# A change to a kernel

A Trainium2 kernel in Tile. Each change is traced through the code before it is run; then its result is given, and at the end why.

## The inputs

From the reference program:

~~~python
kernel_name = 'mk_sandwich_d1_jaxref_r8_cf1b76'
~~~

The reference program's inputs, by name, type and shape:

~~~text
L0_attn_x: float32 [16, 256, 256]
L0_attn_W_Q: float32 [16, 256, 128]
L0_attn_W_K: float32 [16, 256, 128]
L0_attn_W_V: float32 [16, 256, 128]
L0_attn_W_O: float32 [16, 128, 256]
L0_attn_b_Q: float32 [16, 128]
L0_attn_b_K: float32 [16, 128]
L0_attn_b_V: float32 [16, 128]
L0_attn_b_O: float32 [256]
L0_ffn_gate_W_packed: int32 [2048, 128]
L0_ffn_gate_scales: float32 [2048, 8]
L0_ffn_up_W_packed: int32 [2048, 128]
L0_ffn_up_scales: float32 [2048, 8]
L0_ffn_down_W_packed: int32 [256, 1024]
L0_ffn_down_scales: float32 [256, 64]
~~~

## The kernel

This version passes the check below.

~~~python
import math
from collections import deque
from contextlib import ExitStack
import concourse.bass as bass
import concourse.tile as tile
from concourse import mybir
from concourse._compat import with_exitstack
from concourse.masks import make_identity
F32 = mybir.dt.float32
F32R = mybir.dt.float32r
I32 = mybir.dt.int32
AF = mybir.ActivationFunctionType
ALU = mybir.AluOpType
B, S, D, H, E, FF = 16, 256, 256, 16, 128, 2048
P = 128
NT = B * S
TB = 512
NBLK = NT // TB
NG = 8
BIG = 1.0e30
EPS = 1e-5
@with_exitstack
def kernel_body(
    ctx: ExitStack,
    tc: tile.TileContext,
    x: bass.AP,
    wq: bass.AP,
    wk: bass.AP,
    wv: bass.AP,
    wo: bass.AP,
    bq: bass.AP,
    bk: bass.AP,
    bv: bass.AP,
    bo: bass.AP,
    gp: bass.AP,
    gs: bass.AP,
    up: bass.AP,
    us: bass.AP,
    dp: bass.AP,
    ds: bass.AP,
    out: bass.AP,
):
    nc = tc.nc
    qscale = -1.0 / math.sqrt(E)
    const = ctx.enter_context(tc.tile_pool(name="const", bufs=1))
    res = ctx.enter_context(tc.tile_pool(name="res", bufs=1))
    wp = ctx.enter_context(tc.tile_pool(name="w", bufs=2))
    work = ctx.enter_context(tc.tile_pool(name="work", bufs=2))
    small = ctx.enter_context(tc.tile_pool(name="small", bufs=4))
    dram = ctx.enter_context(tc.tile_pool(name="dram", bufs=1, space=bass.MemoryType.DRAM))
    ps = ctx.enter_context(tc.tile_pool(name="ps", bufs=1, space=bass.MemoryType.PSUM))
    def f(ap):
        return ap.bitcast(F32)
    ident = const.tile([P, P], F32, name="ident")
    make_identity(nc, ident)
    mask = const.tile([P, 2 * P], F32, name="mask")
    nc.gpsimd.memset(mask, 0.0)
    nc.gpsimd.affine_select(
        out=mask[:, P:], in_=mask[:, P:], pattern=[[-1, P]],
        compare_op=ALU.is_ge, fill=BIG, base=0, channel_multiplier=1,
    )
    mhalf = const.tile([P, 4], F32, name="mhalf")
    nc.gpsimd.memset(mhalf, -0.5)
    bqk = const.tile([P, 3, H], F32, name="bqk")
    nc.sync.dma_start(bqk[:, 0, :], bq)
    nc.sync.dma_start(bqk[:, 1, :], bk)
    nc.sync.dma_start(bqk[:, 2, :], bv)
    bqs = const.tile([P, H], F32, name="bqs")
    nc.vector.tensor_scalar_mul(bqs, bqk[:, 0, :], qscale)
    bob = const.tile([P, D], F32, name="bob")
    nc.sync.dma_start(bob, bo.unsqueeze(0).to_broadcast([P, D]))
    x1d = dram.tile([NT, D], F32, name="x1d")
    xT = {}
    xT2 = set()
    acc = {}
    urgent, idle = deque(), deque()
    turn = [0]
    def step(jobs):
        while jobs:
            try:
                next(jobs[0])
                return
            except StopIteration:
                jobs.popleft()
    def tick(every=2):
        turn[0] += 1
        step(urgent)
        if turn[0] % every == 0:
            step(idle)
    def finish(jobs):
        while jobs:
            step(jobs)
    def half(t, b, hf):
        r = b * TB + hf * S
        return t[r : r + S, :].rearrange("(t p) d -> p t d", p=P)
    def ln_stats(src):
        n = src.shape[1]
        st = small.tile([P, 2, 6], F32, tag="st", name="st")
        mv = small.tile([P, 2, 2], F32, tag="mv", name="mv")
        rs = small.tile([P, 2], F32, tag="rs", name="rs")
        for t in range(n):
            nc.vector.bn_stats(st[:, t, :], src[:, t, :])
        for t in range(n):
            nc.vector.bn_aggr(mv[:, t, :], st[:, t, :])
        nc.gpsimd.tensor_scalar(rs[:, :n], mv[:, :n, 1], EPS, 1.0, ALU.add, ALU.mult)
        nc.gpsimd.tensor_tensor(rs[:, :n], rs[:, :n], mhalf[:, :n], ALU.pow)
        return mv, rs
    def ln_apply(dst, src, mv, rs, strided=False):
        for t in range(src.shape[1]):
            i = src[:, t, :]
            o = dst[:, t, :]
            if strided:
                i = i.rearrange("p (h two) -> p two h", two=2)
                o = o.rearrange("p (two h) -> p two h", two=2)
            nc.vector.tensor_scalar(
                o, i, mv[:, t, 0:1], rs[:, t : t + 1], ALU.subtract, ALU.mult
            )
    def to_xT(b, hf, xn):
        tp = ps.tile([P, 2, S], F32, tag="tpa", name="tpx")
        for kt in range(2):
            for t in range(2):
                nc.tensor.transpose(
                    tp[:, kt, t * P : (t + 1) * P], xn[:, t, kt * P : (kt + 1) * P], ident
                )
        if hf == 0:
            xT[b] = res.tile([P, 2, 2, TB], F32R, tag=f"xT{b}", name=f"xT{b}")
        cols = slice(hf * S, (hf + 1) * S)
        hi, lo = xT[b][:, 0, :, cols], xT[b][:, 1, :, cols]
        nc.scalar.copy(hi, tp)
        nc.vector.tensor_tensor(lo, tp, f(hi), ALU.subtract)
    def ln1(b):
        for hf in range(2):
            xs = work.tile([P, 2, D], F32, tag="xs", name="xs", bufs=3)
            nc.sync.dma_start(xs, half(x, b, hf))
            mv, rs = ln_stats(xs)
            yield
            yield
            xn = work.tile([P, 2, D], F32, tag="xn", name="xn")
            ln_apply(xn, xs, mv, rs)
            yield
            to_xT(b, hf, xn)
            yield
    W = {}
    RAW = {}
    def w_load(g, n):
        src = {"q": wq, "k": wk, "v": wv, "o": wo}[n]
        raw = work.tile([P, 512], F32, tag="raw", name=f"raw{n}", bufs=4)
        nc.sync.dma_start(raw, src[g])
        RAW[g, n] = raw
    def w_split(g, n):
        raw = RAW.pop((g, n))
        w = wp.tile([P, 2, 512], F32R, tag=f"w{n}", name=f"w{n}", bufs=2)
        c = qscale if n == "q" else 1.0
        nc.scalar.activation(w[:, 0], raw, AF.Copy, scale=c)
        nc.vector.scalar_tensor_tensor(w[:, 1], raw, c, f(w[:, 0]), ALU.mult, ALU.subtract)
        W[n, g] = w.rearrange("p s (k c) -> p s k c", k=2)
    PASSES = ((0, 0), (0, 1), (1, 0))
    def mm3(o, terms, start=True, stop=True):
        n = 3 * len(terms)
        i = 0
        for lhs, rhs in terms:
            for a, c in PASSES:
                nc.tensor.matmul(o, lhs(a), rhs(c), start=start and i == 0, stop=stop and i == n - 1)
                i += 1
    Q, K, V, PR, PT, Z, SC = {}, {}, {}, {}, {}, {}, {}
    def st_qk(u):
        g, b, j = u
        h = 2 * g + j
        xt = xT[b]
        cols = slice(j * E, (j + 1) * E)
        pk = ps.tile([P, TB], F32, tag="pj", name="pk", bufs=3)
        mm3(pk, [(lambda a, kt=kt: W["k", g][:, a, kt, cols], lambda c, kt=kt: xt[:, c, kt, :]) for kt in range(2)])
        kh = work.tile([P, TB], F32R, tag="kh", name="kh")
        kl = work.tile([P, TB], F32R, tag="kl", name="kl")
        kr = work.tile([P, 2, P], F32, tag="kr", name="kr")
        bias = bqk[:, 1, h : h + 1]
        nc.scalar.activation(kh, pk, AF.Identity, bias=bias)
        nc.scalar.activation(kr, pk.rearrange("p (a c) -> p a c", a=2)[:, :, 0:P], AF.Identity, bias=bias)
        nc.vector.scalar_tensor_tensor(kl, pk, bias, f(kh), ALU.add, ALU.subtract)
        K[u] = (kh, kl, kr)
        pq = ps.tile([P, TB], F32, tag="pj", name="pq", bufs=3)
        mm3(pq, [(lambda a, kt=kt: W["q", g][:, a, kt, cols], lambda c, kt=kt: xt[:, c, kt, :]) for kt in range(2)])
        qh = work.tile([P, 2, P], F32R, tag="qh", name="qh")
        ql = work.tile([P, 2, P], F32R, tag="ql", name="ql")
        qr = work.tile([P, 2, P], F32, tag="qr", name="qr")
        bias = bqs[:, h : h + 1]
        pq2 = pq.rearrange("p (a c) -> p a c", a=2)
        nc.scalar.activation(qh, pq2[:, :, P:], AF.Identity, bias=bias)
        nc.scalar.activation(qr, pq2[:, :, 0:P], AF.Identity, bias=bias)
        nc.vector.scalar_tensor_tensor(ql, pq2[:, :, P:], bias, f(qh), ALU.add, ALU.subtract)
        Q[u] = (qh, ql, qr)
    def st_v(g, b, hf):
        xt = xT[b]
        pv = ps.tile([P, 2, 2 * E], F32, tag="pj", name="pv", bufs=3)
        for bi in range(2):
            tok = slice(bi * S + hf * P, bi * S + hf * P + P)
            mm3(pv[:, bi, :], [(lambda a, kt=kt: xt[:, a, kt, tok], lambda c, kt=kt: W["v", g][:, c, kt, :]) for kt in range(2)])
        if hf == 0:
            vh = work.tile([P, 2, 2 * E], F32R, tag="vh", name="vh")
            vl = work.tile([P, 2, 2 * E], F32R, tag="vl", name="vl")
            nc.scalar.copy(vh, pv)
            nc.vector.tensor_tensor(vl, pv, f(vh), ALU.subtract)
            V[g, b] = [vh, vl, None]
        else:
            vr = work.tile([P, 2, 2 * E], F32, tag="vr", name="vr")
            nc.vector.tensor_copy(vr, pv)
            V[g, b][2] = vr
    def st_s(u):
        qh, ql, qr = Q.pop(u)
        kh, kl, kr = K.pop(u)
        pr = work.tile([P, 2, 3, P], F32, tag="pr", name="pr")
        mn = small.tile([P, 2, 2], F32, tag="mn", name="mn")
        sm = small.tile([P, 2, 2], F32, tag="sm", name="sm")
        rc = small.tile([P, 2, 2], F32, tag="rc", name="rc")
        for bi in range(2):
            sc = ps.tile([P, 3 * P], F32, tag="sc", name="sc", bufs=2)
            ks = slice(bi * S, (bi + 1) * S)
            nc.tensor.matmul(sc[:, 0:P], qr[:, bi, :], kr[:, bi, :], start=True, stop=True)
            mm3(sc[:, P:], [(lambda a: (qh, ql)[a][:, bi, :], lambda c: (kh, kl)[c][:, ks])])
            for q, cs in ((0, slice(0, P)), (1, slice(P, 3 * P))):
                nc.vector.tensor_tensor_reduce(
                    sc[:, cs], sc[:, cs], mask[:, 2 * P - (cs.stop - cs.start) :], scale=1.0, scalar=3.0e38,
                    op0=ALU.add, op1=ALU.min, accum_out=mn[:, bi, q : q + 1],
                )
            prf = pr[:, bi].rearrange("p a c -> p (a c)")
            for q, cs in ((0, slice(0, P)), (1, slice(P, 3 * P))):
                nc.scalar.activation(
                    prf[:, cs], sc[:, cs], AF.Exp, bias=mn[:, bi, q : q + 1], scale=-1.0,
                    accum_out=sm[:, bi, q : q + 1],
                )
            nc.vector.reciprocal(rc[:, bi, :], sm[:, bi, :])
            for q, cs in ((0, slice(0, P)), (1, slice(P, 3 * P))):
                nc.gpsimd.tensor_scalar(
                    prf[:, cs], prf[:, cs], rc[:, bi, q : q + 1], 1.0, ALU.mult, ALU.mult
                )
        PR[u] = pr
    def st_t(u):
        pr = PR.pop(u)
        ta = ps.tile([P, 2, S], F32, tag="tpa", name="ta")
        tb = ps.tile([P, 2, P], F32, tag="tpb", name="tb")
        for bi in range(2):
            for c in range(2):
                nc.tensor.transpose(ta[:, bi, c * P : (c + 1) * P], pr[:, bi, c, :], ident)
        for bi in range(2):
            nc.tensor.transpose(tb[:, bi, :], pr[:, bi, 2, :], ident)
        ph = work.tile([P, 2, S], F32R, tag="ph", name="ph")
        pl = work.tile([P, 2, S], F32R, tag="pl", name="pl")
        pt = work.tile([P, 2, P], F32, tag="pt", name="pt")
        nc.scalar.copy(ph, ta)
        nc.vector.tensor_tensor(pl, ta, f(ph), ALU.subtract)
        nc.scalar.copy(pt, tb)
        PT[u] = (ph, pl, pt)
    def st_z(u):
        g, b, j = u
        ph, pl, pt = PT.pop(u)
        vh, vl, vr = V[g, b]
        e = slice(j * E, (j + 1) * E)
        pz = ps.tile([P, TB], F32, tag="pz", name="pz")
        for bi in range(2):
            o = pz[:, bi * S : (bi + 1) * S]
            mm3(o, [(lambda a: (vh, vl)[a][:, bi, e], lambda c: (ph, pl)[c][:, bi, :])], stop=False)
            nc.tensor.matmul(o[:, P:], vr[:, bi, e], pt[:, bi, :], start=False, stop=True)
        zh = work.tile([P, TB], F32R, tag="zh", name="zh", bufs=3)
        zl = work.tile([P, TB], F32R, tag="zl", name="zl", bufs=3)
        bias = bqk[:, 2, 2 * g + j : 2 * g + j + 1]
        nc.scalar.activation(zh, pz, AF.Identity, bias=bias)
        nc.vector.scalar_tensor_tensor(zl, pz, bias, f(zh), ALU.add, ALU.subtract)
        Z[u] = (zh, zl)
    def st_o(g, b, half):
        z = [Z[g, b, j] for j in range(2)]
        po = ps.tile([P, 2, D], F32, tag="pj", name="po", bufs=3)
        for t in range(2):
            tok = slice((2 * half + t) * P, (2 * half + t + 1) * P)
            mm3(po[:, t, :], [(lambda a, j=j: z[j][a][:, tok], lambda c, j=j: W["o", g][:, c, j, :]) for j in range(2)])
        if half == 0 and g == 0:
            acc[b] = res.tile([P, 4, D], F32, tag=f"acc{b}", name=f"acc{b}")
        a = acc[b][:, 2 * half : 2 * half + 2, :]
        nc.vector.tensor_tensor(a, po, bob.unsqueeze(1).to_broadcast([P, 2, D]) if g == 0 else a, ALU.add)
        if half == 1:
            for j in range(2):
                del Z[g, b, j]
            if g == NG - 1:
                urgent.append(mid(b))
    def mid(b):
        for hf in range(2):
            a = acc[b][:, 2 * hf : 2 * hf + 2, :]
            xs = work.tile([P, 2, D], F32, tag="xs", name="xs", bufs=3)
            nc.sync.dma_start(xs, half(x, b, hf))
            mv, rs = ln_stats(a)
            yield
            yield
            ln_apply(a, a, mv, rs)
            nc.gpsimd.tensor_tensor(xs, xs, a, ALU.add)
            nc.sync.dma_start(half(x1d, b, hf), xs)
            yield
            yield
            mv, rs = ln_stats(xs)
            yield
            yield
            xn = work.tile([P, 2, D], F32, tag="xn", name="xn")
            ln_apply(xn, xs, mv, rs, strided=True)
            yield
            to_xT(b, hf, xn)
            yield
        xT2.add(b)
    FW = {}
    FSRC = {"g": (gp, gs, "wq", 2), "u": (up, us, "wk", 2), "d": (dp, ds, "wo", 2)}
    def f_prep(g, n):
        psrc, ssrc, tag, bufs = FSRC[n]
        c = work.tile([P, 2, 256], I32, tag="raw", name="codes", bufs=4)
        pk = work.tile([P, 256], I32, tag="raw", name="packed", bufs=4)
        sc = work.tile([P, 256], F32, tag="vh", name="scales")
        nc.sync.dma_start(pk, psrc[g])
        nc.sync.dma_start(sc, ssrc[g].unsqueeze(1).to_broadcast([8, 16, 256]))
        nc.vector.tensor_scalar(c[:, 0, :], pk, 15, None, ALU.bitwise_and)
        nc.vector.tensor_scalar(c[:, 1, :], pk, 4, 15, ALU.arith_shift_right, ALU.bitwise_and)
        yield
        sg = work.tile([P, 2, 256], F32, tag="vl", name="sg")
        nc.vector.tensor_scalar(sg, c, 8.0, -2.0, ALU.is_ge, ALU.mult)
        nc.vector.tensor_scalar(c, c, 7, None, ALU.bitwise_and)
        yield
        v = work.tile([P, 2, 256], F32, tag="vr", name="v")
        t = work.tile([P, 2, 256], F32, tag="raw", name="t", bufs=4)
        nc.vector.tensor_scalar(t, c, 4.0, 0.5, ALU.max, ALU.mult)
        nc.vector.scalar_tensor_tensor(v, c, 0.5, t, ALU.mult, ALU.add)
        yield
        nc.vector.tensor_scalar(t, c, 6.0, 8.0, ALU.max, ALU.subtract)
        nc.gpsimd.tensor_tensor(v, v, t, ALU.add)
        yield
        nc.vector.scalar_tensor_tensor(v, sg, 1.0, v, ALU.add, ALU.mult)
        nc.gpsimd.tensor_tensor(v, v, sc.unsqueeze(1).to_broadcast([P, 2, 256]), ALU.mult)
        yield
        w = wp.tile([P, 2, 2, 256], F32R, tag=tag, name=f"w{n}", bufs=bufs)
        nc.scalar.copy(w[:, 0], v)
        yield
        nc.gpsimd.tensor_tensor(w[:, 1], v, f(w[:, 0]), ALU.subtract)
        FW[n, g] = w
        yield
    I = {}
    def st_gu(g, b, c):
        xt = xT[b]
        cols = slice(c * P, (c + 1) * P)
        pg = ps.tile([P, TB], F32, tag="pj", name="pg", bufs=3)
        mm3(pg, [(lambda a, kt=kt: FW["g", g][:, a, kt, cols], lambda s, kt=kt: xt[:, s, kt, :]) for kt in range(2)])
        pu = ps.tile([P, TB], F32, tag="sc", name="pu", bufs=2)
        mm3(pu, [(lambda a, kt=kt: FW["u", g][:, a, kt, cols], lambda s, kt=kt: xt[:, s, kt, :]) for kt in range(2)])
        ge = work.tile([P, TB], F32, tag="kh", name="ge")
        nc.scalar.activation(ge, pg, AF.Gelu_apprx_tanh)
        it = work.tile([P, TB], F32, tag="kl", name="it")
        nc.vector.tensor_tensor(it, pu, ge, ALU.mult)
        th, tl, bufs = (("zh", "zl", 3), ("ph", "pl", 2))[c]
        ih = work.tile([P, TB], F32R, tag=th, name="ih", bufs=bufs)
        il = work.tile([P, TB], F32R, tag=tl, name="il", bufs=bufs)
        nc.scalar.copy(ih, it)
        nc.vector.tensor_tensor(il, it, f(ih), ALU.subtract)
        I[g, b, c] = (ih, il)
    def st_d(g, b, half):
        i = [I[g, b, c] for c in range(2)]
        po = ps.tile([P, 2, D], F32, tag=("tpb", "pz")[half], name="pd")
        for t in range(2):
            tok = slice((2 * half + t) * P, (2 * half + t + 1) * P)
            mm3(po[:, t, :], [(lambda a, c=c: i[c][a][:, tok], lambda s, c=c: FW["d", g][:, s, c, :]) for c in range(2)])
        if half == 0 and g == 0:
            acc[b] = res.tile([P, 4, D], F32, tag=f"acc{b}", name=f"facc{b}")
        a = acc[b][:, 2 * half : 2 * half + 2, :]
        if g == 0:
            nc.vector.tensor_copy(a, po)
        else:
            nc.vector.tensor_tensor(a, po, a, ALU.add)
        if half == 1 and g == NG - 1:
            urgent.append(end(b))
    def end(b):
        for hf in range(2):
            a = acc[b][:, 2 * hf : 2 * hf + 2, :]
            xs = work.tile([P, 2, D], F32, tag="xs", name="x1", bufs=3)
            nc.sync.dma_start(xs, half(x1d, b, hf))
            mv, rs = ln_stats(a)
            yield
            yield
            ln_apply(a, a, mv, rs)
            nc.gpsimd.tensor_tensor(xs, xs, a, ALU.add)
            nc.sync.dma_start(half(out, b, hf), xs)
            yield
    units = [(g, b, j) for g in range(NG) for b in range(NBLK) for j in range(2)]
    N = len(units)
    pairs = [(g, b) for g in range(NG) for b in range(NBLK)]
    def split(g, n):
        w_split(g, n)
        yield
    for n in "kqvo":
        w_load(0, n)
    urgent.append(ln1(0))
    finish(urgent)
    for n in "kqvo":
        w_split(0, n)
    urgent.append(ln1(1))
    for i in range(-2, N + 1):
        p = i // 2
        if i % 2 == 0 and 0 <= p < len(pairs):
            g, b = pairs[p]
            if g == 0 and b + 2 < NBLK:
                urgent.append(ln1(b + 2))
            if g + 1 < NG:
                if b == 0:
                    for n in "kqvo":
                        w_load(g + 1, n)
                if 2 <= b < 6:
                    idle.append(split(g + 1, "kqvo"[b - 2]))
            elif b < 3:
                idle.append(f_prep(0, "gud"[b]))
        if i + 1 >= 0 and i + 1 < N:
            st_s(units[i + 1])
            tick()
        odd = i % 2 == 1
        fills = [None, None]
        if not odd and p - 1 >= 0:
            fills = [lambda hf=hf: st_o(*pairs[p - 1], hf) for hf in range(2)]
        if odd and p + 1 < len(pairs):
            fills = [lambda hf=hf: st_v(*pairs[p + 1], hf) for hf in range(2)]
        if fills[0]:
            fills[0]()
            tick()
        if 0 <= i < N:
            st_z(units[i])
            tick()
        if i + 2 < N:
            st_qk(units[i + 2])
            tick()
            tick()
        if fills[1]:
            fills[1]()
            tick()
        if i + 1 >= 0 and i + 1 < N:
            st_t(units[i + 1])
            tick()
    finish(idle)
    for i in range(len(pairs) + 1):
        if i < len(pairs):
            g, b = pairs[i]
            if b == 0:
                finish(idle)
            if g + 1 < NG and b < 3:
                idle.append(f_prep(g + 1, "gud"[b]))
            while b not in xT2:
                step(urgent)
            st_gu(g, b, 0)
            tick(1)
        if i > 0:
            st_d(*pairs[i - 1], 0)
            tick(1)
        if i < len(pairs):
            st_gu(g, b, 1)
            tick(1)
        if i > 0:
            st_d(*pairs[i - 1], 1)
            tick(1)
    finish(urgent)
_OUTS = [((NT, D), "float32")]
def kernel(**inputs):
    import numpy as np
    import concourse.bacc as bacc
    from concourse.bass_utils import run_bass_kernel_spmd
    a = {n.removeprefix("L0_"): np.asarray(v) for n, v in inputs.items()}
    def heads(w):
        return w.reshape(NG, 2, 2, P, E).transpose(0, 3, 2, 1, 4).reshape(NG, P, 512)
    def rows(w):
        return w.reshape(NG, P, 2, P).transpose(0, 3, 2, 1).reshape(NG, P, 256)
    def row_scales(s):
        return s.reshape(NG, P, 2, 8).transpose(0, 3, 2, 1).reshape(NG, 8, 256)
    laid = {
        "x": a["attn_x"].reshape(NT, D),
        "wq": heads(a["attn_W_Q"]),
        "wk": heads(a["attn_W_K"]),
        "wv": heads(a["attn_W_V"]),
        "wo": a["attn_W_O"].reshape(NG, 2, E, D).transpose(0, 2, 1, 3).reshape(NG, P, 512),
        "bq": a["attn_b_Q"].T,
        "bk": a["attn_b_K"].T,
        "bv": a["attn_b_V"].T,
        "bo": a["attn_b_O"],
        "gp": rows(a["ffn_gate_W_packed"]),
        "gs": row_scales(a["ffn_gate_scales"]),
        "up": rows(a["ffn_up_W_packed"]),
        "us": row_scales(a["ffn_up_scales"]),
        "dp": a["ffn_down_W_packed"].reshape(D, NG, P).transpose(1, 2, 0),
        "ds": a["ffn_down_scales"].reshape(D, NG, 8).transpose(1, 2, 0),
    }
    nc = bacc.Bacc("TRN2", target_bir_lowering=False, num_devices=1)
    arrays, args = {}, []
    for name, v in laid.items():
        v = np.ascontiguousarray(v)
        arrays[f"in_{name}"] = v
        args.append(nc.dram_tensor(f"in_{name}", v.shape, mybir.dt.from_np(v.dtype), kind="ExternalInput").ap())
    for i, (shape, dtype) in enumerate(_OUTS):
        dt = mybir.dt.from_np(np.dtype(dtype))
        args.append(nc.dram_tensor(f"out_{i}", shape, dt, kind="ExternalOutput").ap())
    with tile.TileContext(nc) as tc:
        kernel_body(tc, *args)
    r = run_bass_kernel_spmd(nc, [arrays], core_ids=[0])
    return r.results[0]["out_0"].reshape(B, S, D)
~~~

## The check

Each version is built for the chip and then run in the instruction-level simulator with its race detector on. The run must end, and the outputs must be finite and agree with the reference within bounds. A version can fail by a data race, a semaphore race, a deadlock, NaN or inf, wrong values, a read of memory that it has not written, or a refusal by the build. The simulator fills memory that was never written with NaN and refuses most reads of bytes that still belong to an earlier tile. Tile gives a tile its slot at its first write; tiles of one tag take their slots in the order in which the code first writes them, while other ready work may be reordered; a deadlock over slots is found when the kernel is built.

## Change 1, to the kernel above

~~~diff
--- before.py
+++ after.py
@@ -46,7 +46,7 @@
     res = ctx.enter_context(tc.tile_pool(name="res", bufs=1))
     wp = ctx.enter_context(tc.tile_pool(name="w", bufs=2))
     work = ctx.enter_context(tc.tile_pool(name="work", bufs=2))
-    small = ctx.enter_context(tc.tile_pool(name="small", bufs=4))
+    small = ctx.enter_context(tc.tile_pool(name="small", bufs=3))
     dram = ctx.enter_context(tc.tile_pool(name="dram", bufs=1, space=bass.MemoryType.DRAM))
     ps = ctx.enter_context(tc.tile_pool(name="ps", bufs=1, space=bass.MemoryType.PSUM))
     def f(ap):
@@ -62,16 +62,11 @@
     mhalf = const.tile([P, 4], F32, name="mhalf")
     nc.gpsimd.memset(mhalf, -0.5)
     bqk = const.tile([P, 3, H], F32, name="bqk")
-    nc.sync.dma_start(bqk[:, 0, :], bq)
-    nc.sync.dma_start(bqk[:, 1, :], bk)
-    nc.sync.dma_start(bqk[:, 2, :], bv)
     bqs = const.tile([P, H], F32, name="bqs")
-    nc.vector.tensor_scalar_mul(bqs, bqk[:, 0, :], qscale)
     bob = const.tile([P, D], F32, name="bob")
-    nc.sync.dma_start(bob, bo.unsqueeze(0).to_broadcast([P, D]))
     x1d = dram.tile([NT, D], F32, name="x1d")
     xT = {}
-    xT2 = set()
+    xT1, xT2 = set(), set()
     acc = {}
     urgent, idle = deque(), deque()
     turn = [0]
@@ -93,30 +88,30 @@
     def half(t, b, hf):
         r = b * TB + hf * S
         return t[r : r + S, :].rearrange("(t p) d -> p t d", p=P)
-    def ln_stats(src):
-        n = src.shape[1]
-        st = small.tile([P, 2, 6], F32, tag="st", name="st")
-        mv = small.tile([P, 2, 2], F32, tag="mv", name="mv")
-        rs = small.tile([P, 2], F32, tag="rs", name="rs")
+    def ln_stats(srcs):
+        n = len(srcs)
+        st = small.tile([P, 4, 6], F32, tag="st", name="st")
+        mv = small.tile([P, 4, 2], F32, tag="mv", name="mv")
+        rs = small.tile([P, 4], F32, tag="rs", name="rs")
         for t in range(n):
-            nc.vector.bn_stats(st[:, t, :], src[:, t, :])
+            nc.vector.bn_stats(st[:, t, :], srcs[t])
         for t in range(n):
             nc.vector.bn_aggr(mv[:, t, :], st[:, t, :])
         nc.gpsimd.tensor_scalar(rs[:, :n], mv[:, :n, 1], EPS, 1.0, ALU.add, ALU.mult)
         nc.gpsimd.tensor_tensor(rs[:, :n], rs[:, :n], mhalf[:, :n], ALU.pow)
         return mv, rs
-    def ln_apply(dst, src, mv, rs, strided=False):
-        for t in range(src.shape[1]):
-            i = src[:, t, :]
-            o = dst[:, t, :]
-            if strided:
-                i = i.rearrange("p (h two) -> p two h", two=2)
-                o = o.rearrange("p (two h) -> p two h", two=2)
-            nc.vector.tensor_scalar(
-                o, i, mv[:, t, 0:1], rs[:, t : t + 1], ALU.subtract, ALU.mult
-            )
+    def pairs_of_h(ap, out):
+        return ap.rearrange("p (two h) -> p two h" if out else "p (h two) -> p two h", two=2)
+    def ln_apply(dst, src, mv, rs, t):
+        nc.vector.tensor_scalar(dst, src, mv[:, t, 0:1], rs[:, t : t + 1], ALU.subtract, ALU.mult)
+    def ln_shift(mv, rs, n):
+        nb = small.tile([P, 4], F32, tag="nb", name="nb")
+        nc.vector.scalar_tensor_tensor(nb[:, :n], mv[:, :n, 0], -1.0, rs[:, :n], ALU.mult, ALU.mult)
+        return nb
+    def ln_apply_act(dst, src, nb, rs, t):
+        nc.scalar.activation(dst, src, AF.Identity, bias=nb[:, t : t + 1], scale=rs[:, t : t + 1])
     def to_xT(b, hf, xn):
-        tp = ps.tile([P, 2, S], F32, tag="tpa", name="tpx")
+        tp = ps.tile([P, 2, S], F32, tag="tpb", name="tpx")
         for kt in range(2):
             for t in range(2):
                 nc.tensor.transpose(
@@ -128,18 +123,28 @@
         hi, lo = xT[b][:, 0, :, cols], xT[b][:, 1, :, cols]
         nc.scalar.copy(hi, tp)
         nc.vector.tensor_tensor(lo, tp, f(hi), ALU.subtract)
+    def x_load(src, b, hf):
+        xs = work.tile([P, 2, D], F32, tag="xs", name="xs", bufs=4)
+        nc.sync.dma_start(xs, half(src, b, hf))
+        return xs
     def ln1(b):
+        xs = [x_load(x, b, hf) for hf in range(2)]
+        yield
+        yield
+        yield
+        mv, rs = ln_stats([xs[hf][:, t, :] for hf in range(2) for t in range(2)])
+        yield
+        yield
+        yield
         for hf in range(2):
-            xs = work.tile([P, 2, D], F32, tag="xs", name="xs", bufs=3)
-            nc.sync.dma_start(xs, half(x, b, hf))
-            mv, rs = ln_stats(xs)
-            yield
-            yield
             xn = work.tile([P, 2, D], F32, tag="xn", name="xn")
-            ln_apply(xn, xs, mv, rs)
+            for t in range(2):
+                ln_apply(xn[:, t, :], xs[hf][:, t, :], mv, rs, 2 * hf + t)
+            yield
             yield
             to_xT(b, hf, xn)
             yield
+        xT1.add(b)
     W = {}
     RAW = {}
     def w_load(g, n):
@@ -203,7 +208,7 @@
             V[g, b] = [vh, vl, None]
         else:
             vr = work.tile([P, 2, 2 * E], F32, tag="vr", name="vr")
-            nc.vector.tensor_copy(vr, pv)
+            nc.scalar.copy(vr, pv)
             V[g, b][2] = vr
     def st_s(u):
         qh, ql, qr = Q.pop(u)
@@ -282,57 +287,75 @@
             if g == NG - 1:
                 urgent.append(mid(b))
     def mid(b):
+        a = [acc[b][:, t, :] for t in range(4)]
+        xs = [x_load(x, b, hf) for hf in range(2)]
+        xt = [xs[t // 2][:, t % 2, :] for t in range(4)]
+        mv, rs = ln_stats(a)
+        yield
+        yield
+        yield
+        nb = ln_shift(mv, rs, 4)
         for hf in range(2):
-            a = acc[b][:, 2 * hf : 2 * hf + 2, :]
-            xs = work.tile([P, 2, D], F32, tag="xs", name="xs", bufs=3)
-            nc.sync.dma_start(xs, half(x, b, hf))
-            mv, rs = ln_stats(a)
-            yield
-            yield
-            ln_apply(a, a, mv, rs)
-            nc.gpsimd.tensor_tensor(xs, xs, a, ALU.add)
-            nc.sync.dma_start(half(x1d, b, hf), xs)
-            yield
-            yield
-            mv, rs = ln_stats(xs)
-            yield
-            yield
+            for t in range(2 * hf, 2 * hf + 2):
+                ln_apply_act(a[t], a[t], nb, rs, t)
+            yield
+            nc.gpsimd.tensor_tensor(xs[hf], xs[hf], acc[b][:, 2 * hf : 2 * hf + 2, :], ALU.add)
+            nc.sync.dma_start(half(x1d, b, hf), xs[hf])
+            yield
+        yield
+        mv, rs = ln_stats(xt)
+        yield
+        yield
+        yield
+        nb = ln_shift(mv, rs, 4)
+        for hf in range(2):
             xn = work.tile([P, 2, D], F32, tag="xn", name="xn")
-            ln_apply(xn, xs, mv, rs, strided=True)
+            for t in range(2):
+                ln_apply_act(
+                    pairs_of_h(xn[:, t, :], True), pairs_of_h(xt[2 * hf + t], False), nb, rs, 2 * hf + t
+                )
+            yield
             yield
             to_xT(b, hf, xn)
             yield
         xT2.add(b)
     FW = {}
-    FSRC = {"g": (gp, gs, "wq", 2), "u": (up, us, "wk", 2), "d": (dp, ds, "wo", 2)}
-    def f_prep(g, n):
-        psrc, ssrc, tag, bufs = FSRC[n]
-        c = work.tile([P, 2, 256], I32, tag="raw", name="codes", bufs=4)
-        pk = work.tile([P, 256], I32, tag="raw", name="packed", bufs=4)
-        sc = work.tile([P, 256], F32, tag="vh", name="scales")
+    FV = {}
+    FSRC = {"g": (gp, gs, "wq"), "u": (up, us, "wk"), "d": (dp, ds, "wo")}
+    def f_decode(g, n):
+        psrc, ssrc, _ = FSRC[n]
+        tags = ("xn", "xs", "xs", "xs") if g == 0 else ("pr", "vh", "vl", "vr")
+        bufs = 4 if g == 0 else 2
+        ld = work.tile([P, 2, 256], F32, tag=tags[0], name="ld")
+        pk, sc = ld[:, 0, :].bitcast(I32), ld[:, 1, :]
         nc.sync.dma_start(pk, psrc[g])
         nc.sync.dma_start(sc, ssrc[g].unsqueeze(1).to_broadcast([8, 16, 256]))
+        yield
+        yield
+        c = work.tile([P, 2, 256], I32, tag=tags[1], name="codes", bufs=bufs)
+        sg = work.tile([P, 2, 256], F32, tag=tags[2], name="sg", bufs=bufs)
+        t = work.tile([P, 2, 256], F32, tag=tags[3], name="t", bufs=bufs)
+        v = work.tile([P, 2, 256], F32, tag="raw", name="v", bufs=4)
         nc.vector.tensor_scalar(c[:, 0, :], pk, 15, None, ALU.bitwise_and)
         nc.vector.tensor_scalar(c[:, 1, :], pk, 4, 15, ALU.arith_shift_right, ALU.bitwise_and)
-        yield
-        sg = work.tile([P, 2, 256], F32, tag="vl", name="sg")
         nc.vector.tensor_scalar(sg, c, 8.0, -2.0, ALU.is_ge, ALU.mult)
+        yield
         nc.vector.tensor_scalar(c, c, 7, None, ALU.bitwise_and)
-        yield
-        v = work.tile([P, 2, 256], F32, tag="vr", name="v")
-        t = work.tile([P, 2, 256], F32, tag="raw", name="t", bufs=4)
         nc.vector.tensor_scalar(t, c, 4.0, 0.5, ALU.max, ALU.mult)
+        yield
         nc.vector.scalar_tensor_tensor(v, c, 0.5, t, ALU.mult, ALU.add)
-        yield
         nc.vector.tensor_scalar(t, c, 6.0, 8.0, ALU.max, ALU.subtract)
         nc.gpsimd.tensor_tensor(v, v, t, ALU.add)
         yield
+        yield
         nc.vector.scalar_tensor_tensor(v, sg, 1.0, v, ALU.add, ALU.mult)
         nc.gpsimd.tensor_tensor(v, v, sc.unsqueeze(1).to_broadcast([P, 2, 256]), ALU.mult)
-        yield
-        w = wp.tile([P, 2, 2, 256], F32R, tag=tag, name=f"w{n}", bufs=bufs)
+        FV[n, g] = v
+        yield
+    def f_split(g, n):
+        v = FV.pop((n, g))
+        w = wp.tile([P, 2, 2, 256], F32R, tag=FSRC[n][2], name=f"w{n}", bufs=2)
         nc.scalar.copy(w[:, 0], v)
-        yield
         nc.gpsimd.tensor_tensor(w[:, 1], v, f(w[:, 0]), ALU.subtract)
         FW[n, g] = w
         yield
@@ -354,42 +377,59 @@
         nc.scalar.copy(ih, it)
         nc.vector.tensor_tensor(il, it, f(ih), ALU.subtract)
         I[g, b, c] = (ih, il)
+    PD = deque(["tpb", "pz", "tpa"])
     def st_d(g, b, half):
         i = [I[g, b, c] for c in range(2)]
-        po = ps.tile([P, 2, D], F32, tag=("tpb", "pz")[half], name="pd")
-        for t in range(2):
-            tok = slice((2 * half + t) * P, (2 * half + t + 1) * P)
-            mm3(po[:, t, :], [(lambda a, c=c: i[c][a][:, tok], lambda s, c=c: FW["d", g][:, s, c, :]) for c in range(2)])
+        last = g == NG - 1
+        PD.rotate(-1)
+        po = ps.tile([P, 2, D], F32, tag=PD[0], name="pd")
         if half == 0 and g == 0:
             acc[b] = res.tile([P, 4, D], F32, tag=f"acc{b}", name=f"facc{b}")
-        a = acc[b][:, 2 * half : 2 * half + 2, :]
-        if g == 0:
-            nc.vector.tensor_copy(a, po)
-        else:
-            nc.vector.tensor_tensor(a, po, a, ALU.add)
-        if half == 1 and g == NG - 1:
-            urgent.append(end(b))
-    def end(b):
-        for hf in range(2):
-            a = acc[b][:, 2 * hf : 2 * hf + 2, :]
-            xs = work.tile([P, 2, D], F32, tag="xs", name="x1", bufs=3)
-            nc.sync.dma_start(xs, half(x1d, b, hf))
-            mv, rs = ln_stats(a)
-            yield
-            yield
-            ln_apply(a, a, mv, rs)
-            nc.gpsimd.tensor_tensor(xs, xs, a, ALU.add)
-            nc.sync.dma_start(half(out, b, hf), xs)
-            yield
+        each = 1 if last and b == NBLK - 1 else 2
+        for t in range(2):
+            n = 2 * half + t
+            tok = slice(n * P, (n + 1) * P)
+            mm3(po[:, t, :], [(lambda a, c=c: i[c][a][:, tok], lambda s, c=c: FW["d", g][:, s, c, :]) for c in range(2)])
+            if (t + 1) % each == 0:
+                a = acc[b][:, n + 1 - each : n + 1, :]
+                p = po[:, t + 1 - each : t + 1, :]
+                if g == 0:
+                    nc.vector.tensor_copy(a, p)
+                else:
+                    nc.vector.tensor_tensor(a, p, a, ALU.add)
+                if last:
+                    urgent.append(end(b, n + 1 - each, each))
+    def end(b, first, n):
+        r = b * TB + first * P
+        rows = [y[r : r + n * P, :].rearrange("(t p) d -> p t d", p=P) for y in (x1d, out)]
+        a = acc[b][:, first : first + n, :]
+        xs = work.tile([P, 2, D], F32, tag="xs", name="x1", bufs=4)[:, :n, :]
+        nc.sync.dma_start(xs, rows[0])
+        mv, rs = ln_stats([a[:, t, :] for t in range(n)])
+        yield
+        yield
+        nb = ln_shift(mv, rs, n)
+        for t in range(n):
+            ln_apply_act(a[:, t, :], a[:, t, :], nb, rs, t)
+        (nc.vector if b == NBLK - 1 else nc.gpsimd).tensor_tensor(xs, xs, a, ALU.add)
+        nc.sync.dma_start(rows[1], xs)
+        yield
     units = [(g, b, j) for g in range(NG) for b in range(NBLK) for j in range(2)]
     N = len(units)
     pairs = [(g, b) for g in range(NG) for b in range(NBLK)]
     def split(g, n):
         w_split(g, n)
         yield
+    first = ln1(0)
+    next(first)
     for n in "kqvo":
         w_load(0, n)
-    urgent.append(ln1(0))
+    nc.sync.dma_start(bqk[:, 0, :], bq)
+    nc.sync.dma_start(bqk[:, 1, :], bk)
+    nc.sync.dma_start(bqk[:, 2, :], bv)
+    nc.vector.tensor_scalar_mul(bqs, bqk[:, 0, :], qscale)
+    nc.sync.dma_start(bob, bo.unsqueeze(0).to_broadcast([P, D]))
+    urgent.append(first)
     finish(urgent)
     for n in "kqvo":
         w_split(0, n)
@@ -404,10 +444,12 @@
                 if b == 0:
                     for n in "kqvo":
                         w_load(g + 1, n)
-                if 2 <= b < 6:
-                    idle.append(split(g + 1, "kqvo"[b - 2]))
+                if 1 <= b < 3:
+                    idle.extend(split(g + 1, n) for n in ("kq", "vo")[b - 1])
+                if g == NG - 2 and 3 <= b < 6:
+                    idle.append(f_decode(0, "gud"[b - 3]))
             elif b < 3:
-                idle.append(f_prep(0, "gud"[b]))
+                idle.append(f_split(0, "gud"[b]))
         if i + 1 >= 0 and i + 1 < N:
             st_s(units[i + 1])
             tick()
@@ -424,6 +466,8 @@
             st_z(units[i])
             tick()
         if i + 2 < N:
+            while units[i + 2][1] not in xT1:
+                step(urgent)
             st_qk(units[i + 2])
             tick()
             tick()
@@ -435,24 +479,24 @@
             tick()
     finish(idle)
     for i in range(len(pairs) + 1):
-        if i < len(pairs):
+        now = i < len(pairs)
+        stages = []
+        if now:
             g, b = pairs[i]
             if b == 0:
                 finish(idle)
             if g + 1 < NG and b < 3:
-                idle.append(f_prep(g + 1, "gud"[b]))
+                idle.append(f_decode(g + 1, "gud"[b]))
+                idle.append(f_split(g + 1, "gud"[b]))
             while b not in xT2:
                 step(urgent)
-            st_gu(g, b, 0)
-            tick(1)
+            stages.extend((st_gu, (g, b, c)) for c in range(2))
         if i > 0:
-            st_d(*pairs[i - 1], 0)
-            tick(1)
-        if i < len(pairs):
-            st_gu(g, b, 1)
-            tick(1)
-        if i > 0:
-            st_d(*pairs[i - 1], 1)
+            stages.extend((st_d, (*pairs[i - 1], hf)) for hf in range(2))
+        if 0 < i < len(pairs) - 1:
+            stages = [stages[n] for n in (0, 2, 1, 3)]
+        for st, args in stages:
+            st(*args)
             tick(1)
     finish(urgent)
 _OUTS = [((NT, D), "float32")]
~~~

### Trace

1. The hunks, in order.
   - `small` goes from 4 to 3 bufs.
   - The bias DMAs and the `bqs` scaling move below; `xT1` is new.
   - `ln_stats` takes up to four slices. `ln_shift` (tag `nb`) and `ln_apply_act` (ScalarE) are new.
   - `to_xT` moves from PSUM tag `tpa` to `tpb`. `x_load` uses tag `xs` with 4 bufs. `ln1` is reshaped.
   - `vr` is copied by ScalarE.
   - `mid` handles both halves together and keeps two `xs` tiles.
   - `f_prep` becomes `f_decode` (tags `xn`/`xs`, or `pr`/`vh`/`vl`/`vr`, plus `raw`) and `f_split`.
   - `st_d` rotates `PD` over three banks. `end` works on 1 or 2 row tiles.
   - Start-up order, idle scheduling, the `xT1` guard and the FFN stage order change.

2. SBUF space, per partition.
   - `res`: 8 x 8192 + 8 x 4096 = 98304. `wp`: 4 tags x 2 x 4096 = 32768.
   - `work`: xs 8192, xn 4096, raw 8192, kh+kl 8192, kr 2048, qh+ql+qr 6144, vh+vl+vr 12288, pr 6144, ph+pl 8192, pt 2048, zh+zl 12288, together 77824.
   - `const`, padded to 32 bytes: 512+1024+32+192+64+1024 = 2848.
   - `small`: (96 + 6 x 32) x 3 = 864.
   - The total is 212608. The Trainium skill's SBUF page gives 224 KiB less 16 KiB of descriptor scratch, about 208 KiB. It fits by about 200 bytes, a thin margin: a few extra builder constants would fit, much more would not.

3. PSUM: pj 3, sc 2, tpa 1, tpb 1, pz 1 make 8 banks. `tpx` raises `tpb` to 2048 bytes, still one bank. After `PD.rotate(-1)` the tags run pz, tpa, tpb, all existing ones. Each user fills its tile and reads it inside one call, so no one-slot bank is held across a yield.

4. Are the moved biases written before use? `bqk` is filled by three DMAs, and then `tensor_scalar_mul(bqs, bqk[:, 0, :], qscale)` runs. All of this precedes `finish(urgent)` and the first `st_qk` at i=-2. `bob` is first read in `st_o` at i=2. Closed.

5. `ln1` and its guard. `next(first)` emits two `xs` loads, and `finish` exhausts the generator, so `xT1` = {0}. `ln1(1)` is queued before the loop. At i=0 `ln1(2)` joins it, and `st_qk(units[2])` needs b=1; the guard steps `ln1(1)` to StopIteration, which runs `xT1.add(1)`. Can the guard spin on an empty queue? At i=2p, b=p+1 was queued one pair earlier or before the loop, so no. `st_v(pairs[p+1])` runs at i=2p+1, after the guard at i=2p, so its `xT[b]` is complete. For g>0 every b is present.

6. `ln_stats` with n=4: `st` is [P,4,6], `mv` [P,4,2], `rs` [P,4], and `mhalf` is 4 wide. The index `2 * hf + t` matches the list order. `ln_shift` gives (mean x -1) x rs, so Identity(rs*x + nb) = (x - mean)*rs. The ScalarE page of the Trainium skill allows scale and bias as [128,1] pointers, so the operands are legal. The strided form reads `p (h two) -> p two h` and writes contiguous halves, the same permutation as before.

7. `mid`: the first step loads two `xs` tiles and takes statistics of acc. Later acc is normalised in place, `xs[hf]` gets acc added, and the sum is stored to x1d. `xt` views the same tiles, so the second statistics read the sums. Only the head of `urgent` is advanced, so one mid holds 2 of 4 `xs` slots and at most 2 generations of mv/rs in 3 slots. The new `xT{b}` tile waits for the old readers; those are all emitted before `st_o(7,b,1)` queues the mid.

8. Can `f_decode(0)` with three `xs` tiles meet a mid with two, making five in four slots? The decodes are queued at g=6, b=3,4,5. A decode has 7 yields. An iteration has 7 ticks, half of them stepping idle, so a pair gives about 7 idle steps. The third decode ends near (6,6) or (6,7). The first mid is queued by `st_o(7,0,1)` at pair (7,1). They never overlap, and `ln1` ended during g=0. Successive decodes are FIFO and release all three first. Closed.

9. `raw`: four weight loads at (6,0) are consumed by splits queued at b=1,2, ahead of the decodes. The three `v` tiles then wait in 4 slots until `f_split` at g=7, and `w_load` is skipped there. In the FFN each decode is followed at once by its split, so one `v` lives.

10. Weight slots: `f_split(0,"g")` at (7,0) reuses wq of g=6. Its last `st_qk` came at i+2 before, already emitted. wo at (7,2) reuses g=6's, last read at (7,0). In the FFN, split "d" for g+1 is queued at b=2, after `st_d(g-1,7)` ran at b=0. `finish(idle)` at b=0 makes FW ready.

11. `ld`: both halves are DMA-written, `pk` with int32 data through a bitcast and `sc` with 128 x 256 values from [8,16,256]. They keep the element order. `ld` stays held to the last multiply, and its tag has 2 bufs with one decode alive. For g≥1, `pr`/`vh`/`vl`/`vr` have no attention user left.

12. Stage order. For the middle trips it is gu0, d0, gu1, d1: `ph` holds pairs i and i-1, two slots, and i-2 was last read by d1 one trip earlier. At i=63 it is gu0, gu1, d0, d1: `ph` again two, `zh` two of three. At i=64 only d stages run. No tile needs a slot whose last reader is emitted later.

13. `st_d` with each=1: b=7, g=7 reads po[:,0] before the t=1 matmuls start in the same bank. Tile orders same-bank engines. The new `start` clears bits and not data, by the PSUM page of the Trainium skill, and group 0 has ended. `end(b, n + 1 - each, each)` gives firsts 0,2 with n=2, or 0..3 with n=1; the rows from b*TB + first*P cover out exactly once. x1d for b was stored by mid before.

14. Forecast: every new slot lifetime and index closed. The riskiest new access is `f_decode(0)` in the `xs` slots; it closes on `g == NG - 2 and 3 <= b < 6`, well ahead of the first mid. The remaining doubt is the thin SBUF margin of about 200 bytes. A pass is expected.

Verdict before the run: it passes the check (chance of passing: 86 in 100).

### Result

The version passed the check.

## Why change 1 passed

A near version deadlocked:

~~~text
DeadlockException: Deadlock detected!
Tile xn_15406 (needed by I-15407, InstActivation from kernel.py::112) is waiting for a slot of tag 'xn' (without tag= or offset=, a tile's tag is its name) of pool 'work' (bufs=2); all of that tag's slots are held by ld_15190, ld_15387.
Tile t_15245 (needed by I-15268, InstTensorScalarPtr from kernel.py::341) is waiting for a slot of tag 'xs' of pool 'work' (bufs=4); all of that tag's slots are held by codes_15243, sg_15244, xs_15137, xs_15139.
If the tiles on a line above must be live at the same time, raise bufs= for their tag or give some of them another tag.
  line 535, in kernel: with tile.TileContext(nc) as tc:
~~~

From that version to this one:

~~~diff
--- before.py
+++ after.py
@@ -67,5 +67,5 @@
     x1d = dram.tile([NT, D], F32, name="x1d")
     xT = {}
-    xT2 = set()
+    xT1, xT2 = set(), set()
     acc = {}
     urgent, idle = deque(), deque()
@@ -145,4 +145,5 @@
             to_xT(b, hf, xn)
             yield
+        xT1.add(b)
     W = {}
     RAW = {}
@@ -324,5 +325,7 @@
     def f_decode(g, n):
         psrc, ssrc, _ = FSRC[n]
-        ld = work.tile([P, 2, 256], F32, tag="xn", name="ld")
+        tags = ("xn", "xs", "xs", "xs") if g == 0 else ("pr", "vh", "vl", "vr")
+        bufs = 4 if g == 0 else 2
+        ld = work.tile([P, 2, 256], F32, tag=tags[0], name="ld")
         pk, sc = ld[:, 0, :].bitcast(I32), ld[:, 1, :]
         nc.sync.dma_start(pk, psrc[g])
@@ -330,7 +333,7 @@
         yield
         yield
-        c = work.tile([P, 2, 256], I32, tag="xs", name="codes", bufs=4)
-        sg = work.tile([P, 2, 256], F32, tag="xs", name="sg", bufs=4)
-        t = work.tile([P, 2, 256], F32, tag="xs", name="t", bufs=4)
+        c = work.tile([P, 2, 256], I32, tag=tags[1], name="codes", bufs=bufs)
+        sg = work.tile([P, 2, 256], F32, tag=tags[2], name="sg", bufs=bufs)
+        t = work.tile([P, 2, 256], F32, tag=tags[3], name="t", bufs=bufs)
         v = work.tile([P, 2, 256], F32, tag="raw", name="v", bufs=4)
         nc.vector.tensor_scalar(c[:, 0, :], pk, 15, None, ALU.bitwise_and)
@@ -464,4 +467,6 @@
             tick()
         if i + 2 < N:
+            while units[i + 2][1] not in xT1:
+                step(urgent)
             st_qk(units[i + 2])
             tick()
~~~

The place most at risk is a decode sharing `xs` and `xn` with `mid`, which holds two `xs` tiles across its yields and then needs an `xn`. The near version put every decode on those tags. In its run `t_15245` waits for `xs`, whose four slots are held by `codes_15243`, `sg_15244`, `xs_15137` and `xs_15139`. `xn_15406`, needed by an InstActivation (likely `mid`'s strided `ln_apply_act`), waits for `xn`, held by `ld_15190` and `ld_15387` (likely this decode and the next one). The decode waits for `mid`'s `xs` pair and `mid` waits for the `ld` tiles, so the build finds a cycle: 3 + 2 tiles for four slots.

Mids are still pending in the FFN phase, where decodes for g≥1 start; `while b not in xT2: step(urgent)` shows it.

The passing version selects `("pr", "vh", "vl", "vr")` for g≥1, tags whose attention users have all been emitted. The g=0 decodes stay on `xn`/`xs`, but are queued at `g == NG - 2 and 3 <= b < 6`, before `st_o` at g=7 queues the first mid. The deciding rule, that a tile waits until a slot of its tag is free, is in the message. The `xT1` lines guard `xT[b]` and are not part of this cycle.

On a chip. No chip run of this version is shown, and a pass in the simulator leaves that open.

The trace in hindsight. One clause of step 3 is false, without effect: `tpx` does not raise `tpb` to 2048 bytes, because `pd` of `st_d` already used that tag at [P, 2, D] in F32, which is 2048 bytes. The bank count of step 3 stands. Step 8 decided it together with step 11: it named the exact collision, three decode tiles plus two of a mid in four `xs` slots, and closed it for g=0 by the queueing time. Recounted: 7 yields per decode, 7 ticks per iteration, about 7 idle steps per pair. Step 11 closed g≥1 in one line, "have no attention user left"; it did not say that mids still run there, which is the overlap the near version met, nor test the `xn` half of the cycle. Step 2's total recounts to 212608 with about 200 bytes spare. The pass settles that space doubt for the build.

To carry over. When interleaved generators share pool tags, add up the slots each holds across its yields for every phase in which both can be alive, and check whether each then needs a slot that the other holds.
